# Routing phase: filling the `pay` rows with normalised tokens moves from ScalarE copies to SP-queue DMAs, with the waits on `z2`, `pay` and the word column reworked

A Trainium2 kernel in raw Bass, reviewed for correctness before it was run.

## The reference

~~~python
import numpy as np
import jax
import jax.numpy as jnp
def _softmax(x, axis=-1):
    return jax.nn.softmax(x, axis=axis)
def _gelu(x):
    return jax.nn.gelu(x, approximate=True)
def _silu(x):
    return jax.nn.silu(x)
def _sigmoid(x):
    return jax.nn.sigmoid(x)
def _layernorm(x, axis=-1, eps=1e-05):
    m = jnp.mean(x, axis=axis, keepdims=True)
    v = jnp.var(x, axis=axis, keepdims=True)
    return (x - m) / jnp.sqrt(v + eps)
def _scatter_add(tgt, idx, src, axis=0):
    return tgt.at[idx].add(src)
def _segment_sum(src, seg, n):
    return jax.ops.segment_sum(src, seg, n)
kernel_name = 'mk_rec_standalone_d1_rec_r8_3a41ec'
def setup_inputs(seed: int=0):
    np.random.seed(seed)
    _w = jnp.asarray
    def _rec_inputs():
        import jax
        import jax.numpy as jnp
        _rk = jax.random.key(seed)
        r_x = -0.000392918 + 0.999932 * jax.random.normal(jax.random.fold_in(_rk, 1), (512, 32, 128), jnp.float32)
        r_noise = 0.000227908 + 0.99994 * jax.random.normal(jax.random.fold_in(_rk, 2), (512, 32, 8), jnp.float32)
        return (r_x, r_noise)
    r_x, r_noise = _rec_inputs()
    def _L0_rec_setup():
        import jax, jax.numpy as jnp
        import numpy as np
        NEG_INF = -1e+30
        def _layer_norm(x, w, b, eps=1e-05):
            mu = jnp.mean(x, axis=-1, keepdims=True)
            var = jnp.mean(jnp.square(x - mu), axis=-1, keepdims=True)
            return (x - mu) * jax.lax.rsqrt(var + eps) * w + b
        key = jax.random.key(seed)
        ks = jax.random.split(key, 24)
        B, T, C = (512, 32, 128)
        H, hs = (4, 32)
        E, K = (8, 2)
        Hf = 4 * C
        s = 0.02
        inp = {'x': jax.random.normal(ks[0], (B, T, C), jnp.float32), 'noise': jax.random.normal(ks[1], (B, T, E), jnp.float32), 'ln1_w': jnp.ones((C,), jnp.float32), 'ln1_b': jnp.zeros((C,), jnp.float32), 'ln2_w': jnp.ones((C,), jnp.float32), 'ln2_b': jnp.zeros((C,), jnp.float32), 'Wq': s * jax.random.normal(ks[2], (H, C, hs), jnp.float32), 'Wk': s * jax.random.normal(ks[3], (H, C, hs), jnp.float32), 'Wv': s * jax.random.normal(ks[4], (H, C, hs), jnp.float32), 'Wo': s * jax.random.normal(ks[5], (C, C), jnp.float32), 'bo': jnp.zeros((C,), jnp.float32), 'Wr': s * jax.random.normal(ks[6], (C, E), jnp.float32), 'br': jnp.zeros((E,), jnp.float32), 'Wn': s * jax.random.normal(ks[7], (C, E), jnp.float32), 'bn': jnp.zeros((E,), jnp.float32), 'Wsk': s * jax.random.normal(ks[8], (C, 1), jnp.float32), 'bsk': jnp.zeros((1,), jnp.float32), 'W1': s * jax.random.normal(ks[9], (E, C, Hf), jnp.float32), 'b1': jnp.zeros((E, Hf), jnp.float32), 'W2': s * jax.random.normal(ks[10], (E, Hf, C), jnp.float32), 'b2': jnp.zeros((E, C), jnp.float32), 'top_k': K}
        return inp
    _L0_rec_all = _L0_rec_setup()
    _L0_rec_in = {k: v for k, v in _L0_rec_all.items() if k in ('ln1_w', 'ln1_b', 'ln2_w', 'ln2_b', 'Wq', 'Wk', 'Wv', 'Wo', 'bo', 'Wr', 'br', 'Wn', 'bn', 'Wsk', 'bsk', 'W1', 'b1', 'W2', 'b2')}
    del _L0_rec_all
    return {'r_x': r_x, 'r_noise': r_noise, 'L0_rec_ln1_w': _L0_rec_in['ln1_w'], 'L0_rec_ln1_b': _L0_rec_in['ln1_b'], 'L0_rec_ln2_w': _L0_rec_in['ln2_w'], 'L0_rec_ln2_b': _L0_rec_in['ln2_b'], 'L0_rec_Wq': _L0_rec_in['Wq'], 'L0_rec_Wk': _L0_rec_in['Wk'], 'L0_rec_Wv': _L0_rec_in['Wv'], 'L0_rec_Wo': _L0_rec_in['Wo'], 'L0_rec_bo': _L0_rec_in['bo'], 'L0_rec_Wr': _L0_rec_in['Wr'], 'L0_rec_br': _L0_rec_in['br'], 'L0_rec_Wn': _L0_rec_in['Wn'], 'L0_rec_bn': _L0_rec_in['bn'], 'L0_rec_Wsk': _L0_rec_in['Wsk'], 'L0_rec_bsk': _L0_rec_in['bsk'], 'L0_rec_W1': _L0_rec_in['W1'], 'L0_rec_b1': _L0_rec_in['b1'], 'L0_rec_W2': _L0_rec_in['W2'], 'L0_rec_b2': _L0_rec_in['b2']}
def reference(r_x, r_noise, L0_rec_ln1_w, L0_rec_ln1_b, L0_rec_ln2_w, L0_rec_ln2_b, L0_rec_Wq, L0_rec_Wk, L0_rec_Wv, L0_rec_Wo, L0_rec_bo, L0_rec_Wr, L0_rec_br, L0_rec_Wn, L0_rec_bn, L0_rec_Wsk, L0_rec_bsk, L0_rec_W1, L0_rec_b1, L0_rec_W2, L0_rec_b2):
    import jax
    import jax.numpy as jnp
    def _L0_rec_ref(x, noise, ln1_w, ln1_b, ln2_w, ln2_b, Wq, Wk, Wv, Wo, bo, Wr, br, Wn, bn, Wsk, bsk, W1, b1, W2, b2, top_k):
        import jax, jax.numpy as jnp
        import numpy as np
        NEG_INF = -1e+30
        def _layer_norm(x, w, b, eps=1e-05):
            mu = jnp.mean(x, axis=-1, keepdims=True)
            var = jnp.mean(jnp.square(x - mu), axis=-1, keepdims=True)
            return (x - mu) * jax.lax.rsqrt(var + eps) * w + b
        B, T, C = x.shape
        E = Wr.shape[-1]
        h = _layer_norm(x, ln1_w, ln1_b)
        q = jnp.einsum('btc,hcs->bhts', h, Wq)
        k = jnp.einsum('btc,hcs->bhts', h, Wk)
        v = jnp.einsum('btc,hcs->bhts', h, Wv)
        scale = float(C) ** (-0.5)
        wei = jnp.einsum('bhts,bhus->bhtu', q, k) * scale
        causal = jnp.tril(jnp.ones((T, T), bool))
        wei = jnp.where(causal, wei, NEG_INF)
        wei = jax.nn.softmax(wei, axis=-1)
        attn = jnp.einsum('bhtu,bhus->bhts', wei, v)
        attn = attn.transpose(0, 2, 1, 3).reshape(B, T, C)
        x = x + attn @ Wo + bo
        nx = _layer_norm(x, ln2_w, ln2_b)
        logits = nx @ Wr + br
        noise_logits = nx @ Wn + bn
        noisy = logits + noise * jax.nn.softplus(noise_logits)
        _, idx = jax.lax.top_k(noisy, top_k)
        topmask = jax.nn.one_hot(idx, E, dtype=bool).any(axis=-2)
        router_out = jax.nn.softmax(jnp.where(topmask, noisy, NEG_INF), axis=-1)
        skip_prob = jax.nn.sigmoid(nx @ Wsk + bsk)[..., 0]
        non_skip = skip_prob <= 0.5
        expert_out = jnp.zeros_like(nx)
        for e in range(E):
            fe = jax.nn.relu(nx @ W1[e] + b1[e]) @ W2[e] + b2[e]
            expert_out = expert_out + router_out[..., e:e + 1] * fe
        final = jnp.where(non_skip[..., None], x + expert_out, x)
        return final
    y = _L0_rec_ref(r_x, r_noise, L0_rec_ln1_w, L0_rec_ln1_b, L0_rec_ln2_w, L0_rec_ln2_b, L0_rec_Wq, L0_rec_Wk, L0_rec_Wv, L0_rec_Wo, L0_rec_bo, L0_rec_Wr, L0_rec_br, L0_rec_Wn, L0_rec_bn, L0_rec_Wsk, L0_rec_bsk, L0_rec_W1, L0_rec_b1, L0_rec_W2, L0_rec_b2, 2)
    return y
_drawn_inputs = setup_inputs
def setup_inputs(seed=0):
    import zlib
    import numpy as np
    out = dict(_drawn_inputs(seed))
    spreads = {'L0_rec_ln1_w': (1.0, 0.6),
     'L0_rec_ln1_b': (0.0, 0.8),
     'L0_rec_ln2_w': (1.0, 0.594),
     'L0_rec_ln2_b': (0.0, 0.517),
     'L0_rec_bo': (0.0, 0.1),
     'L0_rec_br': (0.0, 0.41),
     'L0_rec_bn': (0.0, 0.588),
     'L0_rec_b1': (0.0, 0.538),
     'L0_rec_b2': (0.0, 0.1)}
    factors = {'L0_rec_Wq': 8.0,
     'L0_rec_Wk': 8.0,
     'L0_rec_Wv': 2.706,
     'L0_rec_Wo': 2.752,
     'L0_rec_Wn': 3.513}
    for name, (base, spread) in spreads.items():
        noise = np.random.default_rng([zlib.crc32(name.encode()), seed]).standard_normal(out[name].shape)
        drawn = base * np.exp(spread * noise) if base else spread * noise
        out[name] = jnp.asarray(drawn.astype(out[name].dtype))
    for name, factor in factors.items():
        out[name] = (out[name] * factor).astype(out[name].dtype)
    return out
~~~

## The kernel before

This version passed the check below.

Parts that the change does not touch are left out, as marked.

~~~python
from contextlib import ExitStack
import concourse.bass as bass
from concourse import mybir
ALU = mybir.AluOpType
ACT = mybir.ActivationFunctionType
AX = mybir.AxisListType
F32 = mybir.dt.float32
F32R = mybir.dt.float32r
BF16 = mybir.dt.bfloat16
U32 = mybir.dt.uint32
P = 128
EPS = 1e-5
NEG = -1e30
def wait(eng, sem, value):
    if not (isinstance(value, int) and value <= 0):
        eng.wait_ge(sem, value)
def build(nc, x, noise, ln1_w, ln1_b, ln2_w, ln2_b, Wq, Wk, Wv, Wo, bo, Wr, br, Wn, bn, Wsk, bsk,
          W1, b1, W2, b2, out):
    B, T, C = x.shape
    H, _, HS = Wq.shape
    E, _, HF = W1.shape
    K = 2
    N = B * T
    J = 4
    G = J * P
    NG = N // G
    NB = P // T
    CH = HF // P
    MG = K * N // G + E
    ER = N + G
    RW = 132
    LW = 96
    NL = 2 * E + 1
    FAR = 1 << 24
    BLANKS = 5
    SCALE = float(C) ** -0.5
# ... lines 37 to 40 left out
    rows = nc.dram_tensor("expert_rows", [E * ER + BLANKS * G, RW], F32, kind="Internal").ap()
    results = nc.dram_tensor("expert_results", [K * N, C], F32, kind="Internal").ap()
    results_t = results.rearrange("(n p k) c -> p n k c", k=K, p=P)
    wsplit1 = nc.dram_tensor("split_weights1", [E * P, 2 * HF + CH], F32, kind="Internal").ap()
    wsplit2 = nc.dram_tensor("split_weights2", [E * P, 2 * HF + 1], F32, kind="Internal").ap()
    ctx = ExitStack()
    with ctx:
        def sb(name, shape, dt=F32):
            return ctx.enter_context(nc.sbuf_tensor(name, shape, dt))
        def sem(name):
            return ctx.enter_context(nc.semaphore(name))
# ... lines 52 to 160 left out
        yin = [y.rearrange("p (j k) c -> p j k c", k=K) for y in yin]
        fin = [z1[:, 0], z1[:, 1], z2[:, 0], z2[:, 1]]
        xg = [pay[:, i // 2, i % 2] for i in range(4)]
        yrow = [(z1, z2)[i // 2][:, i % 2] for i in range(4)]
        ps = ctx.enter_context(nc.psum_tensor("ps", [P, 8, 512], F32))
        s_x_in0 = sem("x_in0")
# ... lines 167 to 200 left out
        s_blank_out = sem("blank_out")
        s_pay_zeroed = sem("pay_zeroed")
        s_norm = sem("norm")
        s_norm_log = sem("norm_log")
# ... lines 205 to 207 left out
        s_z1 = sem("z1_made")
        s_z2 = sem("z2_made")
        s_z1T_made = sem("z1T_made")
        s_hT_made = sem("hT_made")
# ... lines 212 to 238 left out
        s_rank_made = sem("rank_made")
        s_tokens = sem("tokens")
        s_pay_made = sem("pay_made")
        s_word_made = sem("word_made")
        s_sent0 = sem("sent0")
        s_sent1 = sem("sent1")
# ... lines 245 to 278 left out
        s_res_out1 = sem("res_out1")
        s_res_out2 = sem("res_out2")
        s_res_out3 = sem("res_out3")
        s_f_in0 = sem("f_in0")
        s_f_in1 = sem("f_in1")
        s_f_in2 = sem("f_in2")
        s_f_in3 = sem("f_in3")
        s_f_half = sem("f_half")
        s_f_made = sem("f_made")
        s_f_out0 = sem("f_out0")
        s_f_out1 = sem("f_out1")
        s_f_out2 = sem("f_out2")
        s_f_out3 = sem("f_out3")
        x_in, sent = [s_x_in0, s_x_in1], [s_sent0, s_sent1]
        raw_in = [s_raw_in0, s_raw_in1, s_raw_in2, s_raw_in3]
        cut_out = [s_cut_out0, s_cut_out1, s_cut_out2, s_cut_out3]
        w1_in, w2_in = [s_w1_in0, s_w1_in1, s_w1_in2, s_w1_in3], [s_w2_in0, s_w2_in1, s_w2_in2, s_w2_in3]
        e_in = [s_e_in0, s_e_in1, s_e_in2, s_e_in3]
        res_out = [s_res_out0, s_res_out1, s_res_out2, s_res_out3]
        f_in, f_out = [s_f_in0, s_f_in1, s_f_in2, s_f_in3], [s_f_out0, s_f_out1, s_f_out2, s_f_out3]
        Y_BANKS = (4, 7)
        NORM = 5
        SQRT_HALF = 0.5 ** 0.5
        ROUTE = 11
        E1 = E + 1
        BIAS = 6
        SENT = 16 * K * J
        QKV = 16 * 3
        S_BANK, O_BANK, T_BANK, WO_BANK = 0, 1, 2, 3
        BD = 16 * H
        EARLY = len(s_x_early)
        LATE = 5
        CONSTS = 16 * 6
        TABLE = 16
        pay_u = pay[:].bitcast(U32)
        blank_u = blank[:].bitcast(U32)
        def pair(n, par, per):
            if isinstance(n, int):
                return (n // 2) * per
            return n * (per // 2) - par * (per // 2)
        def quad(n, slot, per):
            if isinstance(n, int):
                return (n // 4) * per
            return n * (per // 4) - slot * (per // 4)
        def blocks(eng, body):
            eng.wait_ge(s_table, TABLE)
            used = eng.value_load(blocks_more[0:1, 0:1], min_val=0, max_val=MG - 4) + 4
            for i in range(4):
                body(i, i)
            with eng.Fori(4, MG - 3, 4) as i:
                with eng.If(i < used):
                    for d in range(4):
                        body(i + d, d)
            return used
        def tiles(a, n):
            return a[:, bass.ds(n * J, J), :]
        def tile(a, n, j):
            return a[:, bass.ds(n * J + j, 1), :]
        def pipeline(step):
            for t in range(-2, NG + 3):
                step(t, t % 2)
        def apart(eng, *waits):
            known = [(q, v if isinstance(v, int) else eng.to_reg(v)) for q, v in waits]
            if not all(isinstance(v, int) for _, v in known):
                eng.wait_ge(s_pool_consts, 1)
            for q, v in known:
                wait(eng, q, v)
        def live(n):
            return not isinstance(n, int) or 0 <= n < NG
        def splits(t):
            return (2 * (t + 2), 2 * (t + 2) + 1) if isinstance(t, int) and -2 <= t < 2 else ()
        def has(i):
            return not isinstance(i, int) or i >= 0
        def upto(n):
            return min(n, NG) if isinstance(n, int) else n
        block = ctx.enter_context(nc.Block())
        @block.sync
        def _(sp):
            def load_x(n, par):
                apart(sp, (s_z1, n - 1))
                sp.dma_start(tiles(xres, n), xt[:, bass.ds(n * J, J), :]).then_inc(x_in[par], 16)
            def spread_k(n):
                apart(sp, (s_k_copied, n + 1),
                          (s_s_made, n))
                for h in range(H):
                    part = slice(h * HS, (h + 1) * HS)
                    sp.dma_start(k_bd[part, h], kT[part]).then_inc(s_k_bd, 16)
            def spread_p(n, par):
                apart(sp, (s_pT_made, n + 1),
                          (s_o_made, n))
                for b in range(NB):
                    part = slice(b * T, (b + 1) * T)
                    sp.dma_start(p_bd[part, b], pT[part, par].rearrange("p j h t -> p (j h t)")).then_inc(s_p_bd, 16)
            def step(t, par):
                odd = 1 - par
                n = t - 1
                if live(n):
                    spread_p(n, odd)
                n = t + 3
                if live(n) and not (isinstance(n, int) and n < EARLY):
                    load_x(n, odd)
                n = t
                if live(n) and not (isinstance(n, int) and n < LATE):
                    zero_results(n)
                n = t + 1
                if live(n):
                    spread_k(n)
                for e in splits(t - 1):
                    store_cut(e)
            def load_first(n, arrived):
                sp.dma_start(tiles(xres, n), xt[:, bass.ds(n * J, J), :]).then_inc(arrived, 16)
            def zero_results(n):
                sp.dma_start(results[bass.ds(n * K * G, K * G), :].rearrange("(p r) c -> p r c", p=P),
                             zeros[:].unsqueeze(1).to_broadcast([P, K * J, C])).then_inc(s_results_zeroed, 16)
            def store_cut(e):
                sp.wait_ge(s_cut_low, e + 1)
                for w, split in enumerate((wsplit1, wsplit2)):
                    sp.dma_start(split[e * P:(e + 1) * P, 0:2 * HF], wcut[e % 4][:, w].bitcast(F32)
                                 ).then_inc(cut_out[e % 4], 16)
            load_first(0, s_x_early[0])
            sp.dma_start(norm1[:, 0:1], ln1_w.unsqueeze(1)).then_inc(s_norm1_in, 16)
            sp.dma_start(norm1[:, 1:2], ln1_b.unsqueeze(1)).then_inc(s_norm1_in, 16)
            sp.dma_start(wq[:], Wq.rearrange("h c s -> c h s")).then_inc(s_qkv_in, 16)
            sp.dma_start(wk[:], Wk.rearrange("h c s -> c h s")).then_inc(s_qkv_in, 16)
            sp.dma_start(wv[:], Wv.rearrange("h c s -> c h s")).then_inc(s_qkv_in, 16)
            load_first(1, s_x_early[1])
            load_first(2, s_x_early[2])
            sp.dma_start(h32[:].rearrange("n a g -> n (a g)"), noise_rows).then_inc(s_noise_in, 16)
            sp.dma_start(wo[:], Wo).then_inc(s_consts_in, 16)
            sp.dma_start(norm2[:, 0:1], ln2_w.unsqueeze(1)).then_inc(s_consts_in, 16)
            sp.dma_start(norm2[:, 1:2], ln2_b.unsqueeze(1)).then_inc(s_consts_in, 16)
            sp.wait_ge(s_router_zeroed, 1)
            sp.dma_start(wrouter[:, 0:E], Wr).then_inc(s_consts_in, 16)
# ... lines 412 to 426 left out
            with nc.allow_non_contiguous_dma(reason="a few KB of biases"):
                for e in range(E):
                    sp.dma_start(bias_t[:, e, 0:CH], b1[e].rearrange("(k p) -> p k", p=P)).then_inc(s_biases_in, 16)
                    sp.dma_start(bias_t[:, e, CH:CH + 1], b2[e].unsqueeze(1)).then_inc(s_biases_in, 16)
            sp.wait_ge(s_biases_in, 16 * (4 + 2 * E))
            with nc.allow_non_contiguous_dma(reason="a few KB of biases"):
# ... lines 433 to 441 left out
            for e in range(E):
                first = sp.value_load(fill_u[0:1, e:e + 1], min_val=0, max_val=E * ER - G)
                sp.dma_start(rows[bass.ds(first, G), :].rearrange("(p j) c -> p j c", j=J),
                             blank[:]).then_inc(s_pads_out, 16)
            sp.wait_ge(s_blank_out, 16 * BLANKS)
# ... lines 447 to 449 left out
            for q in cut_out:
                sp.wait_ge(q, 32 * E // 4)
            for q in sent:
                sp.wait_ge(q, SENT * NG // 2)
            def load_block(i, slot):
                row = sp.value_load(rows_at[0:1, bass.ds(i, 1)], min_val=0, max_val=E * ER + (BLANKS - 1) * G)
                at = sp.value_load(weights_at[0:1, bass.ds(i, 1)], min_val=0, max_val=(E - 1) * P)
                apart(sp, (s_x32_made, i - 3),
                          (s_words_kept, i - 3))
                sp.dma_start(xg[slot], rows[bass.ds(row, G), :].rearrange("(p j) c -> p j c", j=J)
                             ).then_inc(e_in[slot], 16)
                apart(sp, (s_yT_made, i - 3))
                sp.dma_start(w1x[:, slot].bitcast(F32), wsplit1[bass.ds(at, P), :]).then_inc(w1_in[slot], 16)
                sp.dma_start(w2x[:, slot].bitcast(F32), wsplit2[bass.ds(at, P), :]).then_inc(w2_in[slot], 16)
            load_block(0, 0)
            used = blocks(sp, lambda i, slot: load_block(i + 1, (slot + 1) % 4))
            apart(sp, *[(q, used * (16 * J // 4)) for q in res_out])
            def load_results(n, slot):
                apart(sp, (s_f_made, n - 3))
                sp.dma_start(yin[slot], results_t[:, bass.ds(n * J, J), :, :]).then_inc(f_in[slot], 16)
            for n in range(4):
                load_results(n, n)
# ... lines 472 to 475 left out
        def _(pe):
# ... lines 477 to 480 left out
            def step(t, par):
                odd = 1 - par
                n = t + 1
                if live(n):
                    pe.wait_ge(s_z1, n + 1)
                    transposes(ps[:, T_BANK, :], z1[:, odd], s_z1T_made)
                n = t
                if live(n):
                    apart(pe, (s_k_bd, n * BD + BD),
                              (s_s_less, n))
                    if isinstance(n, int) and n == 0:
                        pe.wait_ge(s_mask16, 2)
                    nc.tensor.matmul(ps[:, S_BANK, :].rearrange("p (a u) -> p a u", u=T), ident16[:],
                                     mask16[:].unsqueeze(1).to_broadcast([P, J * H, T]), start=True, stop=False)
                    for j in range(J):
                        for b in range(NB):
# ... lines 497 to 502 left out
                if live(n):
                    pe.wait_ge(s_hT_made, n + 1)
                    if isinstance(n, int) and n == 0:
                        pe.wait_ge(s_qkv_in, QKV)
                    nc.tensor.matmul(ps[:, 4, :], wq[:].rearrange("c h s -> c (h s)"), hT[:],
# ... lines 508 to 511 left out
                if live(n):
                    apart(pe, (s_p_bd, n * BD + BD),
                              (s_v_copied, n + 1))
                    for j in range(J):
                        for h in range(H):
                            m = nc.tensor.matmul(ps[h * HS:(h + 1) * HS, O_BANK, j * P:(j + 1) * P],
                                                 v_sb[:, odd, j, h * HS:(h + 1) * HS],
                                                 p_bd[:, :, (j * H + h) * T:(j * H + h + 1) * T],
                                                 start=True, stop=True, tile_position=(0, h * HS))
# ... lines 521 to 542 left out
                if live(n):
                    pe.wait_ge(s_oT_made, n + 1)
                    wait(pe, s_x1_made, n)
                    if isinstance(n, int) and n == 0:
                        pe.wait_ge(s_consts_in, CONSTS)
                        pe.wait_ge(s_bias_cut, BIAS)
                    nc.tensor.matmul(ps[:, WO_BANK, :].rearrange("p (j c) -> p j c", j=J), ones[:],
                                     bias3[:, LW:LW + C].unsqueeze(1).to_broadcast([P, J, C]),
                                     start=True, stop=False)
                    for j in range(J):
# ... lines 553 to 556 left out
                if live(n):
                    pe.wait_ge(s_z2, n + 1)
                    transposes(ps[:, T_BANK, :], z2[:, par], s_z2T_made)
                n = t - 2
                if live(n):
                    pe.wait_ge(s_nT_made, n + 1)
                    wait(pe, s_route, n * ROUTE - 1)
                    if isinstance(n, int) and n == 0:
                        pe.wait_ge(s_noise_kept, 2)
                    nc.tensor.matmul(ps[:, 7, 0:J * LW].rearrange("p (j l) -> p j l", j=J), ones[:],
                                     bias3[:, 0:LW].unsqueeze(1).to_broadcast([P, J, LW]),
                                     start=True, stop=False)
                    for j in range(J):
                        m = nc.tensor.matmul(ps[:, 7, j * LW:(j + 1) * LW], nT[:, j * P:(j + 1) * P], wrouter[:],
                                             start=False, stop=(j == J - 1))
                    m.then_inc(s_logits_made, 1)
                if isinstance(t, int) and t in (0, 1):
                    pe.wait_ge(s_noise_in, 16)
                    wait(pe, s_noise_kept, t)
# ... lines 576 to 610 left out
            def experts(i, slot):
                for c in range(CH):
                    if has(i - 1):
                        second_layer(i - 1, (slot - 1) % 4, c)
                    first_layer(i, slot, c)
                    if c == 0 and has(i - 2):
                        rows_out(i - 2)
                    if c == 1:
# ... lines 619 to 630 left out
        def _(act):
# ... lines 632 to 636 left out
            def step(t, par):
                odd = 1 - par
                n = t - 3
                if live(n):
# ... lines 641 to 650 left out
                if live(n):
                    act.wait_ge(s_z1T_made, n + 1)
                    wait(act, s_v_made, n)
                    if isinstance(n, int) and n == 0:
                        act.wait_ge(s_norm_signs, 1)
                    nc.scalar.activation(hT[:], ps[:, T_BANK, :], ACT.Identity, bias=norm1[:, 1:2],
# ... lines 657 to 666 left out
                                         scale=SQRT_HALF).then_inc(s_norm_sq, 1)
                n = t + 2
                if live(n):
                    act.wait_ge(s_norm, (t + 3) * NORM)
                    wait(act, s_z1T_made, n - 1)
                    norm_rows(z1[:, par], 0, n).then_inc(s_z1, 1)
                n = t + 1
                if live(n):
                    act.wait_ge(s_q_made, n + 1)
                    wait(act, s_s_made, n)
                    nc.scalar.activation(qT[:], ps[:, 4, :], ACT.Copy).then_inc(s_q_copied, 1)
                n = t
                if live(n):
                    act.wait_ge(s_s_less, n + 1)
                    wait(act, s_p_norm, n)
                    nc.scalar.activation(probs[:], sc_m[:], ACT.Exp, scale=SCALE).then_inc(s_exp_made, 1)
                n = t - 1
                if live(n):
                    act.wait_ge(s_o_made, n + 1)
                    wait(act, s_wo_made, n)
                    nc.scalar.activation(oT[:].rearrange("c j b t -> c (j b t)"), ps[:, O_BANK, :],
                                         ACT.Copy).then_inc(s_oT_made, 1)
                n = t + 1
                if live(n):
                    act.wait_ge(s_k_made, n + 1)
                    nc.scalar.activation(kT[:], ps[:, 6, :], ACT.Copy).then_inc(s_k_copied, 1)
                n = t - 2
                if live(n):
                    act.wait_ge(s_norm, (t + 3) * NORM)
                    wait(act, s_z2T_made, n - 1)
                    norm_rows(z2[:, par], 1, n).then_inc(s_z2, 1)
                n = t - 2
                if live(n):
                    act.wait_ge(s_z2T_made, n + 1)
                    wait(act, s_logits_made, n)
                    if isinstance(n, int) and n == 0:
                        act.wait_ge(s_norm_signs, 2)
                    nc.scalar.activation(nT[:], ps[:, T_BANK, :], ACT.Identity, bias=norm2[:, 1:2],
                                         scale=norm2[:, 0:1]).then_inc(s_nT_made, 1)
                n = t + 1
                if live(n):
                    act.wait_ge(s_v_made, n + 1)
                    wait(act, s_o_made, n - 1)
                    nc.scalar.activation(v_sb[:, odd].rearrange("p j c -> p (j c)"), ps[:, 5, :],
                                         ACT.Copy).then_inc(s_v_copied, 1)
                n = t - 2
                if live(n):
                    wait(act, sent[par], pair(n, par, SENT))
                    if isinstance(n, int) and n == 0:
                        act.wait_ge(s_pay_zeroed, 1)
                        act.wait_ge(s_tokens, 1)
                    nc.scalar.activation(pay_u[:, par, :, :, C], token[:, bass.ds(n, 1)].rearrange("p a k j -> p (a k) j"),
                                         ACT.Copy).then_inc(s_word_made, 1)
                    nc.scalar.activation(pay[:, par, :, :, 0:C], z2[:, par].unsqueeze(1).to_broadcast([P, K, J, C]),
                                         ACT.Copy).then_inc(s_pay_made, 1)
                if isinstance(t, int) and t in (0, 1):
                    act.wait_ge(s_noise_turned, t + 1)
                    half = slice(t * E // 2, (t + 1) * E // 2)
                    nc.scalar.activation(noise_sb[:, half].rearrange("p e n -> p (e n)"), ps[:, 7, :],
                                         ACT.Copy).then_inc(s_noise_kept, 1)
                n = t - 3
                if live(n):
                    act.wait_ge(s_route, n * ROUTE + 4)
                    nc.scalar.activation(tiles(top2, n), top[:, :, 0:K], ACT.Copy).then_inc(s_top_kept, 1)
                for e in splits(t):
                    slot = e % 4
                    act.wait_ge(raw_in[slot], 32 * (e // 4 + 1))
                    wait(act, cut_out[slot], 32 * (e // 4))
                    nc.scalar.activation(wcut[slot][:, :, 0:HF], raws[slot].rearrange("p (w f) -> p w f", w=2),
                                         ACT.Copy).then_inc(s_cut_high, 1)
            nc.scalar.preload_act_table_set("natural_log_exp_and_others")
            act.wait_ge(s_pool_consts, 1)
            pipeline(step)
            act.wait_ge(s_route, NG * ROUTE)
            act.wait_ge(s_gate_diff, 1)
            nc.scalar.activation(gexp[:], gdiff[:], ACT.Exp).then_inc(s_gate_exp, 1)
            def affine_rows(i):
                act.wait_ge(s_xgT_made, i + 1)
                wait(act, s_x_lo, i)
                nc.scalar.activation(x32[:], ps[:, 5, :], ACT.Identity, bias=norm2[:, 1:2],
                                     scale=norm2[:, 0:1]).then_inc(s_x32_made, 1)
            def experts(i, slot):
                for c in range(CH):
                    act.wait_ge(s_h_made, i * CH + c + 1)
                    wait(act, s_h_lo, i * CH + c - 1)
                    b1_c = w1x[:, slot, 2 * HF + c:2 * HF + c + 1].bitcast(F32)
                    nc.scalar.activation(h32[:, c % 2], ps[:, c, :], ACT.Relu, bias=b1_c).then_inc(s_h32_made, 1)
                    wait(act, s_y_part, (i - 1) * CH + c + 1)
                    nc.scalar.activation(hhi[:, c], ps[:, c, :], ACT.Relu, bias=b1_c).then_inc(s_h_hi, 1)
                    if c == 1:
                        affine_rows(i + 1)
            affine_rows(0)
            blocks(nc.scalar, experts)
            def store(n, slot):
                act.wait_ge(s_f_made, n + 1)
                act.dma_start(out_t[:, bass.ds(n * J, J), :], fin[slot]).then_inc(f_out[slot], 16)
            with nc.scalar.Fori(0, NG - 3, 4) as n:
                for d in range(4):
# ... lines 765 to 768 left out
        def _(dve):
# ... lines 770 to 790 left out
            def step(t, par):
                odd = 1 - par
                norms = [(w, n) for w, n in ((1, t - 2), (0, t + 2)) if live(n)]
                which = slice(0 if live(t + 2) else 1, 2 if live(t - 2) else 1)
# ... lines 795 to 800 left out
                if norms:
                    if live(t + 2):
                        if isinstance(t, int) and t + 2 < EARLY:
                            dve.wait_ge(s_x_early[t + 2], 16)
                        else:
                            apart(dve, (x_in[par], pair(t + 2, par, 16) + 16 - 8 * EARLY))
                    for w, n in norms[::-1]:
                        if w == 1:
# ... lines 809 to 816 left out
                    m.then_inc(s_norm, 1)
                if isinstance(t, int) and t == -2:
                    ev.memset(k_bd, 0.0).then_inc(s_bd_zeroed, 1)
                    turn_scale(norm1, s_norm1_in, 32)
                    make_masks()
                if isinstance(t, int) and t == -1:
                    ev.memset(p_bd, 0.0).then_inc(s_bd_zeroed, 1)
                if isinstance(t, int) and t == 0:
                    turn_scale(norm2, s_consts_in, CONSTS)
                    cut_biases()
                n = t - 3
                if live(n):
                    logit = ps[:, 7, 0:J * LW].rearrange("p (j l) -> p j l", j=J)
                    dve.wait_ge(s_noise_log, n + 1)
                    if isinstance(n, int) and n == 0:
                        dve.wait_ge(s_noise_kept, 2)
                    ev.scalar_tensor_tensor(spl[:], logit[:, :, E:2 * E], 0.0, nlog[:], ALU.max,
                                            ALU.add).then_inc(s_route, 1)
                    dve.wait_ge(s_route, n * ROUTE + 1)
                    ev.tensor_tensor(nsp[:], spl[:], noise_sb[:, :, bass.ds(n * J, J)].rearrange("p e j -> p j e"),
                                     ALU.mult).then_inc(s_route, 1)
                    dve.wait_ge(s_route, n * ROUTE + 2)
                    ev.tensor_tensor(noisy[:], nsp[:], logit[:, :, 0:E], ALU.add).then_inc(s_route, 1)
                if norms:
# ... lines 841 to 846 left out
                    if live(t - 2):
                        wait(dve, s_z2, t - 2)
                    ev.scalar_tensor_tensor(rstd[:, which], newt_b[:, which], -1.5, rstd0[:, which], ALU.add,
                                            ALU.mult).then_inc(s_norm, 1)
# ... lines 851 to 854 left out
                if live(n):
# ... lines 856 to 859 left out
                    wait(dve, s_exp_made, n)
                    ev.tensor_tensor(sc_m[:], sc, smax[:].unsqueeze(3).to_broadcast([P, J, H, T]),
                                     ALU.subtract).then_inc(s_s_less, 1)
                n = t - 3
                if live(n):
# ... lines 865 to 873 left out
                    apart(dve, (s_route, n * ROUTE + 5),
                               (s_skip_sign, n + 1))
                    ev.scalar_tensor_tensor(top_f[:], skip_sign[:].unsqueeze(1).to_broadcast([P, K, J]), float(E),
                                            top_i[:, :, 0:K].rearrange("p j k -> p k j"),
                                            ALU.mult, ALU.max).then_inc(s_route, 1)
                    dve.wait_ge(s_route, n * ROUTE + 6)
                    ev.tensor_tensor(hot[:].rearrange("p k j e -> p (k j) e"),
                                     top_f[:].rearrange("p k j -> p (k j)").unsqueeze(2).to_broadcast([P, K * J, E1]),
                                     expert_no[:].unsqueeze(1).to_broadcast([P, K * J, E1]),
                                     ALU.is_equal).then_inc(s_route, 1)
                    dve.wait_ge(s_route, n * ROUTE + 7)
# ... lines 885 to 907 left out
                if live(n):
                    dve.wait_ge(s_route, n * ROUTE + 10)
                    wait(dve, sent[odd], pair(n, odd, SENT))
                    with nc.allow_low_precision(reason="whole numbers below 2**24 + 1"):
                        ev.tensor_reduce(rows_of[:, odd].rearrange("p (k j) -> p k j", k=K), rowhot[:], AX.X,
# ... lines 913 to 923 left out
            dve.wait_ge(s_table, 1)
            ev.tensor_tensor(over[:], count[:].unsqueeze(2).to_broadcast([P, E, NG]),
                             steps512[:].unsqueeze(1).to_broadcast([P, E, NG]), ALU.is_gt).then_inc(s_table, 1)
            dve.wait_ge(s_table, 2)
            ev.tensor_reduce(blocks_of[:], over[:], AX.X, ALU.add).then_inc(s_table, 1)
            dve.wait_ge(s_table, 3)
            ev.tensor_tensor(ends3[:], below[:], blocks_of[:].unsqueeze(1).to_broadcast([P, E, E]),
                             ALU.mult).then_inc(s_table, 1)
            dve.wait_ge(s_table, 4)
            ev.tensor_reduce(ends[:], ends3[:], AX.X, ALU.add).then_inc(s_table, 1)
            ev.tensor_scalar(jump[:], blocks_of[:], float(-G), float(ER), ALU.mult, ALU.add).then_inc(s_table, 1)
            dve.wait_ge(s_table, 6)
            ev.tensor_tensor(past[:], ends[:].unsqueeze(1).to_broadcast([P, MG + 1, E]),
                             block_no[:].unsqueeze(2).to_broadcast([P, MG + 1, E]), ALU.is_le).then_inc(s_table, 1)
            dve.wait_ge(s_table, 7)
            ev.tensor_tensor(past_jump[:], past[:], jump[:].unsqueeze(1).to_broadcast([P, MG + 1, E]),
                             ALU.mult).then_inc(s_table, 1)
            ev.tensor_reduce(exp_f[:], past[:], AX.X, ALU.add).then_inc(s_table, 1)
# ... lines 942 to 945 left out
            ev.scalar_tensor_tensor(rows_at[:], block_no[:], float(G), row_part[:], ALU.mult,
                                    ALU.add).then_inc(s_table, 1)
            ev.tensor_tensor(fours_used[:], fours[:], ends[:, E - 1:E].to_broadcast([P, MG // 4]),
                             ALU.is_lt).then_inc(s_table, 1)
            dve.wait_ge(s_table, 13)
# ... lines 951 to 983 left out
            def experts(i, slot):
                par = slot % 2
                for c in range(CH):
                    if c == 3 and has(i - 1):
                        copy_yT(i - 1, (slot - 1) % 4)
                    dve.wait_ge(s_h_hi, i * CH + c + 1)
                    wait(dve, s_y_part, (i - 1) * CH + c + 1)
                    ev.tensor_tensor(hlo[:, c], h32[:, c % 2], hhi[:, c].bitcast(F32), ALU.subtract).then_inc(s_h_lo, 1)
                    if c == 0 and has(i - 2):
                        copy_rows(i - 2, (slot - 2) % 4)
                    if c == 1:
# ... lines 995 to 1021 left out
        def _(pool):
# ... lines 1023 to 1044 left out
            g.iota(steps512[:], [[G, NG]], base=0, channel_multiplier=0, allow_small_or_imprecise_dtypes=True)
            g.iota(fours[:], [[4, MG // 4]], base=0, channel_multiplier=0, allow_small_or_imprecise_dtypes=True)
            g.iota(block_no[:], [[1, MG + 1]], base=0, channel_multiplier=0, allow_small_or_imprecise_dtypes=True)
            pool.wait_ge(s_ident_set, 1)
            g.affine_select(ident[:], ident[:], pattern=[[-1, P]], compare_op=ALU.not_equal, fill=1.0, base=0,
                            channel_multiplier=1)
            pool.wait_ge(s_mask_set, 3)
            g.affine_select(in_batch[:], in_batch[:], pattern=[[-T, NB], [-1, T]], compare_op=ALU.is_ge, fill=NEG,
                            base=0, channel_multiplier=1).then_inc(s_batch_mask, 1)
            pool.wait_ge(s_batch_mask, 1)
            g.affine_select(in_batch[:], in_batch[:], pattern=[[-T, NB], [0, T]], compare_op=ALU.is_ge, fill=0.0,
                            base=0, channel_multiplier=1)
            g.affine_select(before[:], before[:], pattern=[[1, P]], compare_op=ALU.is_gt, fill=0.0, base=0,
                            channel_multiplier=-1)
            g.affine_select(below[:], below[:], pattern=[[1, E], [-1, E]], compare_op=ALU.is_ge, fill=0.0, base=0,
                            channel_multiplier=0).then_inc(s_pool_consts, 1)
            g.iota(token[:], [[K * G, NG], [1, K], [K * P, J]], base=0, channel_multiplier=K,
                   allow_small_or_imprecise_dtypes=True).then_inc(s_tokens, 1)
            for e in range(4):
                load_raw(e)
            g.memset(pay[:], 0.0).then_inc(s_pay_zeroed, 1)
            g.memset(blank[:], 0.0).then_inc(s_blank_set, 1)
            pool.wait_ge(s_blank_set, 1)
            g.iota(blank_u[:, :, C:C + 1], [[0, J]], base=FAR, channel_multiplier=0).then_inc(s_blank_word, 1)
            def step(t, par):
                odd = 1 - par
                n = t - 3
                if live(n):
                    apart(pool, (s_route, n * ROUTE + ROUTE),
                                (s_word_made, n + 1),
                                (s_pay_made, n + 1))
                    for k in range(K):
                        for j in range(J):
                            g.indirect_dma_start(rows, bass.IndirectOffsetOnAxis(
                                ap=rows_of[:, odd, k * J + j:k * J + j + 1], axis=0),
                                pay[:, odd, k, j, :], None, bounds_check=E * ER - 1,
                                oob_is_err=False).then_inc(sent[odd], 16)
            for e in range(E):
                slot = e % 4
                if 1 <= e <= 4:
                    pool.wait_ge(s_cut_low, e)
                    load_raw(e + 3)
                pool.wait_ge(s_cut_high, e + 1)
                g.tensor_tensor(wcut[slot][:, :, HF:2 * HF], raws[slot].rearrange("p (w f) -> p w f", w=2),
                                wcut[slot][:, :, 0:HF].bitcast(F32), ALU.subtract).then_inc(s_cut_low, 1)
            pool.wait_ge(s_pay_zeroed, 1)
            pipeline(step)
            def scatter(i, slot):
                apart(pool, (s_yrow_copied, i + 1))
                for j in range(J):
                    g.indirect_dma_start(results, bass.IndirectOffsetOnAxis(
                        ap=words[:, slot, j:j + 1], axis=0),
                        yrow[slot][:, j, :], None, bounds_check=K * N - 1,
                        oob_is_err=False).then_inc(res_out[slot], 16)
            def experts(i, slot):
                if has(i - 2):
                    scatter(i - 2, (slot - 2) % 4)
            pool.wait_ge(s_results_zeroed, 16 * NG)
            used = blocks(nc.gpsimd, experts)
            scatter(used - 2, 2)
            scatter(used - 1, 3)
_INS = ['r_x', 'r_noise', 'L0_rec_ln1_w', 'L0_rec_ln1_b', 'L0_rec_ln2_w', 'L0_rec_ln2_b', 'L0_rec_Wq', 'L0_rec_Wk',
        'L0_rec_Wv', 'L0_rec_Wo', 'L0_rec_bo', 'L0_rec_Wr', 'L0_rec_br', 'L0_rec_Wn', 'L0_rec_bn', 'L0_rec_Wsk',
        'L0_rec_bsk', 'L0_rec_W1', 'L0_rec_b1', 'L0_rec_W2', 'L0_rec_b2']
def kernel(**inputs):
# ... lines 1110 to 1115 left out
    for name in _INS:
        a = _np.ascontiguousarray(inputs[name])
        arrays[f"in_{name}"] = a
        args.append(nc.dram_tensor(f"in_{name}", a.shape, _mybir.dt.from_np(a.dtype), kind="ExternalInput").ap())
    out = nc.dram_tensor("out_0", inputs['r_x'].shape, _mybir.dt.float32, kind="ExternalOutput").ap()
# ... lines 1121 to 1124 left out
~~~

## The change

The normalised tokens in `z2` have to be copied K times into the payload rows that Pool scatters to the experts. The change takes this large broadcast copy off ScalarE and lets SP issue K SBUF-to-SBUF DMAs per group in a new `load_pay`, one pipeline step later. ScalarE keeps only the small copy of the token word, moved to the same step. `s_pay_made` now counts DMA completions, `PAY = 16 * K` per group, and ScalarE waits on it before it rewrites a `z2` half.

~~~diff
--- before.py
+++ after.py
@@ -305,8 +305,9 @@
         SENT = 16 * K * J
         QKV = 16 * 3
         S_BANK, O_BANK, T_BANK, WO_BANK = 0, 1, 2, 3
         BD = 16 * H
+        PAY = 16 * K
         EARLY = len(s_x_early)
         LATE = 5
         CONSTS = 16 * 6
         TABLE = 16
@@ -368,13 +369,23 @@
                           (s_o_made, n))
                 for b in range(NB):
                     part = slice(b * T, (b + 1) * T)
                     sp.dma_start(p_bd[part, b], pT[part, par].rearrange("p j h t -> p (j h t)")).then_inc(s_p_bd, 16)
+            def load_pay(n, par):
+                wait(sp, s_z2, n + 1)
+                wait(sp, sent[par], pair(n, par, SENT))
+                if n == 0:
+                    sp.wait_ge(s_pay_zeroed, 1)
+                for k in range(K):
+                    sp.dma_start(pay[:, par, k, :, 0:C], z2[:, par]).then_inc(s_pay_made, 16)
             def step(t, par):
                 odd = 1 - par
                 n = t - 1
                 if live(n):
                     spread_p(n, odd)
+                n = t - 3
+                if live(n):
+                    load_pay(n, odd)
                 n = t + 3
                 if live(n) and not (isinstance(n, int) and n < EARLY):
                     load_x(n, odd)
                 n = t
@@ -693,8 +704,9 @@
                 n = t - 2
                 if live(n):
                     act.wait_ge(s_norm, (t + 3) * NORM)
                     wait(act, s_z2T_made, n - 1)
+                    wait(act, s_pay_made, PAY * (n - 1))
                     norm_rows(z2[:, par], 1, n).then_inc(s_z2, 1)
                 n = t - 2
                 if live(n):
                     act.wait_ge(s_z2T_made, n + 1)
@@ -708,25 +720,21 @@
                     act.wait_ge(s_v_made, n + 1)
                     wait(act, s_o_made, n - 1)
                     nc.scalar.activation(v_sb[:, odd].rearrange("p j c -> p (j c)"), ps[:, 5, :],
                                          ACT.Copy).then_inc(s_v_copied, 1)
-                n = t - 2
-                if live(n):
-                    wait(act, sent[par], pair(n, par, SENT))
-                    if isinstance(n, int) and n == 0:
-                        act.wait_ge(s_pay_zeroed, 1)
-                        act.wait_ge(s_tokens, 1)
-                    nc.scalar.activation(pay_u[:, par, :, :, C], token[:, bass.ds(n, 1)].rearrange("p a k j -> p (a k) j"),
-                                         ACT.Copy).then_inc(s_word_made, 1)
-                    nc.scalar.activation(pay[:, par, :, :, 0:C], z2[:, par].unsqueeze(1).to_broadcast([P, K, J, C]),
-                                         ACT.Copy).then_inc(s_pay_made, 1)
                 if isinstance(t, int) and t in (0, 1):
                     act.wait_ge(s_noise_turned, t + 1)
                     half = slice(t * E // 2, (t + 1) * E // 2)
                     nc.scalar.activation(noise_sb[:, half].rearrange("p e n -> p (e n)"), ps[:, 7, :],
                                          ACT.Copy).then_inc(s_noise_kept, 1)
                 n = t - 3
                 if live(n):
+                    wait(act, sent[odd], pair(n, odd, SENT))
+                    if isinstance(n, int) and n == 0:
+                        act.wait_ge(s_pay_zeroed, 1)
+                        act.wait_ge(s_tokens, 1)
+                    nc.scalar.activation(pay_u[:, odd, :, :, C], token[:, bass.ds(n, 1)].rearrange("p a k j -> p (a k) j"),
+                                         ACT.Copy).then_inc(s_word_made, 1)
                     act.wait_ge(s_route, n * ROUTE + 4)
                     nc.scalar.activation(tiles(top2, n), top[:, :, 0:K], ACT.Copy).then_inc(s_top_kept, 1)
                 for e in splits(t):
                     slot = e % 4
@@ -1071,9 +1079,9 @@
                 n = t - 3
                 if live(n):
                     apart(pool, (s_route, n * ROUTE + ROUTE),
                                 (s_word_made, n + 1),
-                                (s_pay_made, n + 1))
+                                (s_pay_made, PAY * (n + 1)))
                     for k in range(K):
                         for j in range(J):
                             g.indirect_dma_start(rows, bass.IndirectOffsetOnAxis(
                                 ap=rows_of[:, odd, k * J + j:k * J + j + 1], axis=0),
~~~

## The check

The check is the build for the chip, then a run in the instruction-level simulator with its race detector on. The run must end, and the outputs must be finite and agree with the reference within bounds. The ways it can end:

A. it passes
B. a data race: two accesses to the same memory (SBUF, PSUM or DRAM) that nothing orders, a PSUM bank conflict among them
C. a semaphore race: a wait that different increments can meet, or an increment or clear that is not ordered with a wait and can change what the wait sees
D. deadlock or hang: instructions wait on each other for ever, whether the build finds the cycle, the simulator stops, or the run times out
E. NaN or inf turns up in an output or on the way
F. wrong values: finite, but they differ from the reference by more than the check allows
G. a read of memory that was never written or still holds another tile's data, or an access out of bounds
H. the build refuses the kernel: no space, an operand or instruction that the hardware rules do not allow, or a check of the builder such as low-precision accumulation
I. the chip stops the program with an error

## The review, before the run

NG is 32, and `pipeline` runs t from -2 to 34 with Python ints. Every wait value below is therefore a constant.

**Indices and parity.** `load_pay(n, odd)` with n = t-3 picks half n % 2 of `z2` and `pay`. That matches `norm_rows(z2[:, par], 1, n)` at n = t-2 and Pool's `pay[:, odd, k, j, :]`. Safe.

**Shapes and dtypes.** Source and destination are both [P, J, C]. `z2` also leaves by DMA as `fin` into the F32 output, so no cast is involved. Safe.

**Zeroing and the word column.** SP waits on `s_pay_zeroed` at n == 0, and ScalarE waits on `s_pay_zeroed` and `s_tokens`. The DMA writes columns 0:C and ScalarE writes column C, so the bytes are disjoint. Safe.

**`pay` reuse.** Both writers wait on `sent[...]` at `pair(n, ..., SENT)`, which means the scatters of n-2 have landed. Safe.

**`z2` reuse, by count.** `wait(act, s_pay_made, PAY * (n - 1))` asks for 32(n-1), the total of groups 0 to n-2. Group n-2 is the last reader of that half. The number is right.

**Deadlock.** z2(n) on ScalarE step n+2 needs `load_pay(n-2)` from SP step n+1. That needs pT(n), z2(n-2) and the scatters of n-4, all from earlier work. No cycle.

**After the loop.** SP waits for all of `sent`, which covers all 1024 counts of `s_pay_made`, before `z2` and `pay` are reused. Safe.

**The semaphore itself.** Each group adds 2 × 16 to the single `s_pay_made`. A wait at 32(n+1) proves group n landed only if group n+1 cannot add to the count before then. So the question is whether `load_pay(n+1)` is issued only after `load_pay(n)` completes.

- Its `s_z2 >= n+2` comes from z2(n+1), whose ScalarE wait is `PAY * n`. That covers groups up to n-1, not n.
- Its `sent[par]` wait covers the scatters of n-1, which needed groups up to n-1 only.
- The SP waits between the two calls are `load_x` on `s_z1`, `spread_k` on `s_k_copied` and `s_s_made`, and `spread_p` on `s_pT_made` and `s_o_made`. They belong to the attention chain, and nothing visible there depends on Pool's scatter of n or on `load_pay(n)`.

So two groups may be in flight together. Take n = 2 on ScalarE, step 4, which waits for 32. Just before it, oT(3) needed O(3), which needed `spread_p(3)` from SP step 4. The next SP call is `load_pay(1)`, whose `s_z2 >= 2` is already met and whose `sent` value is 0.

By SP's own guards alone, `load_pay(1)` can be adding counts while `load_pay(0)` is still in flight. One DMA from each group, or partial counts of all four, also reaches 32. Pool's `(s_pay_made, PAY * (n + 1))` has the same ambiguity and could scatter a payload row that is not complete.

Issuing from one queue does not help. The Trainium skill's page "DMA: Bandwidth & Descriptors" says completion is not FIFO per issuing engine, and that in-flight DMAs should not share a semaphore.

The kernel's other reused buffers keep their groups apart. `x_in` and `sent` are split by parity, and `s_x_early`, `w1_in`, `e_in` and `f_in` have one semaphore per slot. `s_k_bd` and `s_p_bd` are single, but `spread_k` and `spread_p` wait on `s_s_made` and `s_o_made`, so the previous batch has been consumed. `load_pay` has neither protection.

In typical timing a group's DMAs finish well within a step, so the values would probably be right. The race detector judges order rather than luck. Two semaphores by parity would close it: `load_pay(n+2)` already waits for the scatters of n, which waited for group n.

Least trust: `.then_inc(s_pay_made, 16)` in `load_pay` against its two waiters.

A 0.13, B 0.09, C 0.71, D 0.02, E 0.01, F 0.02, G 0.01, H 0.01, I 0.00.

Forecast: C

## The result

The version failed with a semaphore race.

~~~text
SemaphoreRace: SP (I-161) increments semaphore 180:pay_made from 32 to 48 and is not ordered after Pool (I-9556)'s wait for it >= 32, which can be met by SP (I-144) (incremented it to 16), SP (I-145) (incremented it to 32) and also by SP (I-145) (incremented it to 32) and this update: on hardware the wait may pass after either.
~~~

## The repair

A later version passed the same check. Against the failing version:

~~~diff
--- before.py
+++ after.py
@@ -232,19 +232,20 @@
         s_logits_made = sem("logits_made")
         s_route = sem("route")
         s_noise_abs = sem("noise_abs")
         s_noise_exp = sem("noise_exp")
         s_noise_log = sem("noise_log")
         s_skip_sign = sem("skip_sign")
         s_top_kept = sem("top_kept")
         s_rank_made = sem("rank_made")
         s_tokens = sem("tokens")
-        s_pay_made = sem("pay_made")
+        s_pay_in0 = sem("pay_in0")
+        s_pay_in1 = sem("pay_in1")
         s_word_made = sem("word_made")
         s_sent0 = sem("sent0")
         s_sent1 = sem("sent1")
         s_table = sem("table")
         s_fill_u = sem("fill_u")
         s_gate_exp = sem("gate_exp")
         s_gate_diff = sem("gate_diff")
         s_gate = sem("gate")
         s_pads_out = sem("pads_out")
@@ -283,18 +284,19 @@
         s_f_in1 = sem("f_in1")
         s_f_in2 = sem("f_in2")
         s_f_in3 = sem("f_in3")
         s_f_half = sem("f_half")
         s_f_made = sem("f_made")
         s_f_out0 = sem("f_out0")
         s_f_out1 = sem("f_out1")
         s_f_out2 = sem("f_out2")
         s_f_out3 = sem("f_out3")
+        pay_in = [s_pay_in0, s_pay_in1]
         x_in, sent = [s_x_in0, s_x_in1], [s_sent0, s_sent1]
         raw_in = [s_raw_in0, s_raw_in1, s_raw_in2, s_raw_in3]
         cut_out = [s_cut_out0, s_cut_out1, s_cut_out2, s_cut_out3]
         w1_in, w2_in = [s_w1_in0, s_w1_in1, s_w1_in2, s_w1_in3], [s_w2_in0, s_w2_in1, s_w2_in2, s_w2_in3]
         e_in = [s_e_in0, s_e_in1, s_e_in2, s_e_in3]
         res_out = [s_res_out0, s_res_out1, s_res_out2, s_res_out3]
         f_in, f_out = [s_f_in0, s_f_in1, s_f_in2, s_f_in3], [s_f_out0, s_f_out1, s_f_out2, s_f_out3]
         Y_BANKS = (4, 7)
         NORM = 5
@@ -370,19 +372,19 @@
                 for b in range(NB):
                     part = slice(b * T, (b + 1) * T)
                     sp.dma_start(p_bd[part, b], pT[part, par].rearrange("p j h t -> p (j h t)")).then_inc(s_p_bd, 16)
             def load_pay(n, par):
                 wait(sp, s_z2, n + 1)
                 wait(sp, sent[par], pair(n, par, SENT))
                 if n == 0:
                     sp.wait_ge(s_pay_zeroed, 1)
                 for k in range(K):
-                    sp.dma_start(pay[:, par, k, :, 0:C], z2[:, par]).then_inc(s_pay_made, 16)
+                    sp.dma_start(pay[:, par, k, :, 0:C], z2[:, par]).then_inc(pay_in[par], 16)
             def step(t, par):
                 odd = 1 - par
                 n = t - 1
                 if live(n):
                     spread_p(n, odd)
                 n = t - 3
                 if live(n):
                     load_pay(n, odd)
                 n = t + 3
@@ -699,19 +701,19 @@
                                          ACT.Copy).then_inc(s_oT_made, 1)
                 n = t + 1
                 if live(n):
                     act.wait_ge(s_k_made, n + 1)
                     nc.scalar.activation(kT[:], ps[:, 6, :], ACT.Copy).then_inc(s_k_copied, 1)
                 n = t - 2
                 if live(n):
                     act.wait_ge(s_norm, (t + 3) * NORM)
                     wait(act, s_z2T_made, n - 1)
-                    wait(act, s_pay_made, PAY * (n - 1))
+                    wait(act, pay_in[par], pair(n, par, PAY))
                     norm_rows(z2[:, par], 1, n).then_inc(s_z2, 1)
                 n = t - 2
                 if live(n):
                     act.wait_ge(s_z2T_made, n + 1)
                     wait(act, s_logits_made, n)
                     if isinstance(n, int) and n == 0:
                         act.wait_ge(s_norm_signs, 2)
                     nc.scalar.activation(nT[:], ps[:, T_BANK, :], ACT.Identity, bias=norm2[:, 1:2],
                                          scale=norm2[:, 0:1]).then_inc(s_nT_made, 1)
@@ -1074,19 +1076,19 @@
             g.memset(blank[:], 0.0).then_inc(s_blank_set, 1)
             pool.wait_ge(s_blank_set, 1)
             g.iota(blank_u[:, :, C:C + 1], [[0, J]], base=FAR, channel_multiplier=0).then_inc(s_blank_word, 1)
             def step(t, par):
                 odd = 1 - par
                 n = t - 3
                 if live(n):
                     apart(pool, (s_route, n * ROUTE + ROUTE),
                                 (s_word_made, n + 1),
-                                (s_pay_made, PAY * (n + 1)))
+                                (pay_in[odd], pair(n, odd, PAY) + PAY))
                     for k in range(K):
                         for j in range(J):
                             g.indirect_dma_start(rows, bass.IndirectOffsetOnAxis(
                                 ap=rows_of[:, odd, k * J + j:k * J + j + 1], axis=0),
                                 pay[:, odd, k, j, :], None, bounds_check=E * ER - 1,
                                 oob_is_err=False).then_inc(sent[odd], 16)
             for e in range(E):
                 slot = e % 4
                 if 1 <= e <= 4:
~~~

## Why

**The lines.** `load_pay` issues K = 2 DMAs per group, each with `.then_inc(s_pay_made, 16)`, all on one semaphore. Pool's step waits for `(s_pay_made, PAY * (n + 1))`, where `PAY = 16 * K` is 32. Such a count proves that group n has landed only if group n+1 cannot add to it first.

**The message, counted out.** `load_pay` runs for n = 0, 1, 2 and so on in SP's program order, with 32 counts per group.
- The steps to 16 and to 32 (I-144, I-145) are the two DMAs of `load_pay(0)`.
- The step from 32 to 48 (I-161) is the first DMA of `load_pay(1)`.
- Pool's wait for 32 (I-9556) is the one for n = 0, because `PAY * (n + 1)` equals 32 only there.

The intended set is I-144 plus I-145. I-145 plus I-161 is also 32 counts, a set without I-144.

**Why nothing orders I-161 after Pool's wait.** `load_pay(1)` runs in SP's step t = 4 and has three guards.
- `wait(sp, s_z2, n + 1)` asks for 2. That count comes from ScalarE's `norm_rows` for n = 1, in step t = 3. Its own wait on `s_pay_made` is `PAY * 0`, which `wait` drops.
- `wait(sp, sent[par], pair(n, par, SENT))` is `pair(1, 1, SENT)` = 0 and is dropped too.
- The `s_pay_zeroed` wait applies only at n == 0.

Pool's wait stands behind `(s_route, n * ROUTE + ROUTE)`, the end of group 0's routing, and none of these guards waits for Pool to pass it, so SP can get ahead of it. The same holds later: the `sent` wait of `load_pay(n+1)` covers the scatters of group n-1, not those of group n.

The earlier version could use one semaphore. There `s_pay_made` rose by 1 per ScalarE activation, in that engine's order, and was not raised by DMAs.

**The repair.** It splits the semaphore by half into `pay_in = [s_pay_in0, s_pay_in1]`. DMAs of group n now raise `pay_in[par]`, and both waiters count their own parity only.
- Pool waits for `pair(n, odd, PAY) + PAY`, which is 32 for n = 0 and n = 1, and 64 for n = 2 and n = 3.
- ScalarE waits for `pair(n, par, PAY)`, which is 32 at n = 2: group 0, the last reader of that `z2` half.

The next group to raise the same semaphore is n+2, and existing lines order it after both waits. `load_pay(n+2)` waits on `sent[par]` for the scatters of group n, which Pool issues only after its wait. It also waits for `s_z2` to reach n+3, which follows ScalarE's wait before `norm_rows` of n+2.

This is a cure: the sum that meets a wait can no longer include a younger group. The two DMAs of one group still share a semaphore, which is sound because both waiters ask for the whole group.

**Lines with no part in it.** The move of the token-word copy to n = t-3, `s_word_made`, the `s_pay_zeroed` and `s_tokens` waits, the shapes in `load_pay` and the place of `load_pay` in SP's step all stay in the repaired version.

**Not settled.** Only one race is printed. ScalarE's `wait(act, s_pay_made, PAY * (n - 1))` has the same ambiguity by its code, but no run above shows it reported. Nothing above shows whether the failing version's output values were right.

## On a chip

It could do harm on a chip, in some timings. The Trainium skill's page "DMA: Bandwidth & Descriptors" says each DMA's engines post their counts separately, that two DMAs in flight on one semaphore can meet a wait before the first has fully landed, and that stale partitions were observed that way on trn2. Here Pool could scatter payload rows that have not fully arrived, or ScalarE could overwrite a `z2` half still being read; this kernel was not run on a chip above.

## The review in hindsight

The review was right in letter, semaphore and cure. The deciding step was to ask whether `load_pay(n+1)` is issued only after `load_pay(n)` completes, and then to take the two guards in turn: `s_z2` reaches back to group n-1 and `sent[par]` to the scatters of n-1. It did not stop at the correct totals in "`z2` reuse, by count".

The worked example used ScalarE's wait at n = 2, while the tool reported Pool's wait at n = 0. Both name the same `load_pay(1)`, whose `sent` wait and the wait behind its `s_z2` are zero; Pool's wait stands one pipeline step earlier. The review still named both waiters.

One detail is loose. "One DMA from each group" is how the printed message names its second set. By the skill page, each engine's increment lands after that engine's earlier writes, and these 128-partition copies all use the same 16 engines, so on hardware the mixture of partial counts is the dangerous case. The review's split by parity is what the repair does, and the reason the review gave holds in the code.

## What to carry to other kernels

When a copy moves from a compute engine to DMAs, check its completion semaphore again: a running total that was sound for in-order increments need not be sound for DMA completions. For each wait, ask which later DMA on the same semaphore could already be in flight, and name the wait that holds that DMA back. If none does, give each buffer slot its own semaphore, and confirm that the slot's next DMA waits for something that follows each of the old waits on that semaphore. A correct total for the intended group is not enough.
